# A change to a kernel

A Trainium2 kernel in raw Bass. Each change is traced through the code before it is run; then its result is given, and at the end why.

## The inputs

From the reference program:

~~~python
kernel_name = 'mk_gnn_resnorm_d4_gnn_r8_a44f54'
~~~

The reference program's inputs, by name, type and shape:

~~~text
x: float32 [6250, 128]
src: int32 [206250]
dst: int32 [206250]
edge_attr_64: float32 [206250, 64]
L0_gnn_W1: float32 [320, 128]
L0_gnn_b1: float32 [128]
L0_gnn_W2: float32 [128, 128]
L0_gnn_b2: float32 [128]
L0_gnn_U1: float32 [256, 128]
L0_gnn_c1: float32 [128]
L0_gnn_U2: float32 [128, 128]
L0_gnn_c2: float32 [128]
L0_gnn_gamma: float32 [128]
L0_gnn_beta: float32 [128]
L1_gnn_W: float32 [128, 128]
L1_gnn_att_src: float32 [4, 32]
L1_gnn_att_dst: float32 [4, 32]
L1_gnn_gat_bias: float32 [128]
L1_gnn_skip_W: float32 [128, 128]
L1_gnn_skip_b: float32 [128]
L1_gnn_ln_g: float32 [128]
L1_gnn_ln_b: float32 [128]
L2_gnn_W_src: float32 [128, 128]
L2_gnn_b_src: float32 [128]
L2_gnn_W_dst: float32 [128, 128]
L2_gnn_b_dst: float32 [128]
L2_gnn_W_val: float32 [128, 128]
L2_gnn_b_val: float32 [128]
L2_gnn_attn_l: float32 [4, 32]
L2_gnn_attn_r: float32 [4, 32]
L3_gnn_W: float32 [128, 128]
L3_gnn_att_src: float32 [8, 16]
L3_gnn_att_dst: float32 [8, 16]
L3_gnn_bias: float32 [128]
L3_gnn_gamma: float32 [128]
L3_gnn_beta: float32 [128]
~~~

## The kernel

This version passes the check below. Parts that the changes do not touch are left out, as marked.

~~~python
import concourse.bass as bass
from concourse import mybir
from contextlib import ExitStack
def gnn_program(nc, A, out):
    fp32 = mybir.dt.float32
    i32 = mybir.dt.int32
    ALU = mybir.AluOpType
    ACT = mybir.ActivationFunctionType
    AX = mybir.AxisListType
    P = 128
    N = out.shape[0]
    E = A["edge_attr_64"].shape[1]
    ED = A["edge_attr_64"].shape[0]
    K = A["src"].shape[2]
    CH = A["src"].shape[0]
    TILES = K * CH
    PAIRS = CH // 2
    PIECES = 4
    PIECE = TILES // PIECES
    WIN = 32
    BLK = 512
    NP = A["x"].shape[0]
    NBLK = NP // BLK
    Q = BLK // P
    GR = -(-K // 4)
    LAYERS = 4
    HEADS = [1, 4, 4, 8]
    HM = max(HEADS)
    BIG = float(2 ** 100)
# ... lines 30 to 32 left out
    def tiles_of(g):
        return min(4, K - 4 * g)
    ctx = ExitStack()
    with ctx:
        def sb(name, shape, dt=fp32):
            return ctx.enter_context(nc.sbuf_tensor(name, shape, dt))
        def sem(name):
            return ctx.enter_context(nc.semaphore(name))
        def pair(name):
            return [sem(f"{name}{b}") for b in range(2)]
        def dram(name, shape, dt=fp32):
            return nc.dram_tensor(name, shape, dt, kind="Internal").ap()
        width = [P] + [P + h for h in HEADS[1:]]
        rows = [dram(f"rows{l}", (NP, width[l])) for l in range(LAYERS)]
# ... lines 47 to 57 stand in the diff
        row_head = {h: sb(f"row_head{h}", [P, h]) for h in (4, 8)}
        row_tile = {h: sb(f"row_tile{h}", [P, K]) for h in (4, 8)}
# ... lines 60 to 65 stand in the diff
        join = sb("join", [HM, 2, 2, K])
        wtab = sb("wtab", [P, 2, K * P])
# ... lines 68 to 72 left out
        cdiag = sb("cdiag", [HM, HM * K])
        notfirst = sb("notfirst", [P, K])
# ... lines 75 to 92 stand in the diff
        rstd = sb("rstd", [P, Q])
        bnst = sb("bnst", [P, NBLK, 6])
# ... lines 95 to 97 left out
        w1e = sb("w1e", [ED, P])
# ... lines 99 to 116 left out
        cols = sb("cols", [P, len(COL)])
        skipb = sb("skipb", [P, 1])
# ... lines 119 to 133 stand in the diff
        tables_in = sem("edge_tables_stored")
        gathered = [pair(f"gathered_l{l}_") for l in range(LAYERS)]
        win_loaded = [pair(f"windows_loaded_l{l}_") for l in range(LAYERS)]
        idx_loaded = pair("indices_loaded")
        ef_loaded = pair("edge_features_loaded")
        brk_loaded = pair("breaks_loaded")
        messages = pair("messages_ready")
# ... lines 141 to 146 stand in the diff
        pre_added = pair("preactivation_added")
        hidden = sem("hidden_ready")
        sc_copied, sc_turned = sem("scores_copied"), sem("scores_turned")
# ... lines 150 to 152 left out
        cdiag_ready, carry_spread = sem("carry_diagonal_ready"), sem("carry_spread")
        dst_ready = pair("target_scores_ready")
        vec = sem("vector_score_step")
# ... lines 156 to 162 stand in the diff
        agg_in, agg_out, agg_copied = (sem(f"aggregate_{w}") for w in ("ready", "multiplied", "copied"))
# ... lines 164 to 169 stand in the diff
        new_ready, new_kept = sem("new_features_ready"), sem("new_features_kept")
        new_turned, new_copied = sem("new_features_turned"), sem("new_features_copied")
        tab_out, tab_ready, stored = sem("table_rows_multiplied"), sem("table_rows_ready"), sem("table_rows_stored")
# ... lines 173 to 175 left out
        N_BUILT = 10
        STEP_FIRST, STEP_ATT, STEP_TABLES, STEP_END = 1, 3, 13, 22
        VEC = 6
        def chunks(l, i, b):
# ... lines 180 to 185 stand in the diff
            return (l - 1) * PAIRS + i
        def blocks(layers, l, k):
            return NBLK * sum(m < l for m in layers) + k
# ... lines 189 to 193 left out
        def _(sp):
# ... lines 195 to 235 left out
            for l in range(LAYERS):
# ... lines 237 to 241 left out
                H = HEADS[l]
                with sp.Fori(0, PAIRS) as i:
                    for b in range(2):
                        t0 = (2 * i + b) * K
                        sp.wait_ge(gathered[l][b], 16 * K * i)
                        sp.dma_start(idx[:, b, :], A["src"][bass.ds(2 * i + b, 1), :, :]
# ... lines 248 to 254 stand in the diff
                            sp.wait_ge(messages[b], guses(l, i))
                            for h in range(H):
                                sp.dma_start(brk[h * K:(h + 1) * K, b, :],
                                             breaks[bass.ds(t0, K), :]).then_inc(brk_loaded[b], 16)
                            sp.dma_start(join[0:H, b, :, :], joins[:, bass.ds(t0, K)].unsqueeze(0)
                                         .to_broadcast([H, 2, K])).then_inc(brk_loaded[b], 16)
                        _, first = nc.values_load_multi_w_load_instructions(
                            base_i[0:1, bass.ds(t0, K)], engines=(sp.engine,), min_val=0, max_val=N,
# ... lines 263 to 272 stand in the diff
                             rowsof(new)).then_inc(final, 16)
            sp.wait_ge(new_ready, blocks(MID, 3, NBLK))
# ... lines 275 to 279 left out
        def _(pool):
# ... lines 281 to 302 left out
            def node_norms(l, k):
                for j in range(NORMS[l]):
                    pool.wait_ge(var_ready, norms_before(l, k) + j + 1)
                    nc.gpsimd.tensor_tensor(rstd[:, :], varn[:, :], minus_half[:, :], ALU.pow).then_inc(rstd_ready, 1)
            for l in range(LAYERS):
# ... lines 308 to 313 stand in the diff
                        if l == 0:
                            pool.wait_ge(summed[b], uses(l, i))
                        else:
# ... lines 317 to 323 stand in the diff
                                bass.IndirectOffsetOnAxis(idx[:, b, t:t + 1], 0)).then_inc(gathered[l][b], 16)
            pool.wait_ge(bn_var, 1)
            nc.gpsimd.tensor_tensor(bnsc[:, 0:1], bnsc[:, 0:1], minus_half[:, 0:1], ALU.pow).then_inc(bn_rstd, 1)
# ... lines 327 to 329 left out
        def _(pe):
# ... lines 331 to 334 left out
            for k in range(4):
                nc.tensor.matmul(ps_mT[:, k * P:(k + 1) * P], ones[0:1, :], rowv[0:1, k, :], start=True, stop=True)
# ... lines 337 to 350 stand in the diff
                    last = nc.tensor.transpose(dst[:, q * P:(q + 1) * P], src[:, q * P:(q + 1) * P], ident[:, :])
                last.then_inc(signal, 1)
            def node_block(l, k):
                pe.wait_ge(x_in, blocks(ALL, l, k) + 1)
# ... lines 355 to 360 stand in the diff
                    nc.tensor.matmul(pn_a, rowv[0:1, RW["L0_gnn_b2"], :], f2[0:1, :], start=False,
                                     stop=True).then_inc(agg_out, 1)
                    pe.wait_ge(old_copied, blocks(SOME, l, k) + 1)
# ... lines 364 to 377 left out
                if l < 3:
# ... lines 379 to 385 left out
                    for q in range(Q):
                        last = nc.tensor.matmul(pn_tab[:, q, 0:cw], xt[:, q * P:(q + 1) * P], w[:, :],
                                                start=True, stop=bias is None)
                        if bias is not None:
                            last = nc.tensor.matmul(pn_tab[:, q, 0:cw], ones[0:1, :], brow[0:1, bias, 0:cw],
# ... lines 391 to 393 left out
            def turn_membership(l, i, b):
                pe.wait_ge(memb_ready, chunks(l, i, b) + 1)
                pe.wait_ge(memb_copied, chunks(l, i, b))
                for g in range(GR):
                    n = tiles_of(g) * WIN
# ... lines 399 to 405 stand in the diff
                pe.wait_ge(win_loaded[l][b], 16 * K * (i + 1))
# ... lines 407 to 430 stand in the diff
                pe.wait_ge(sc_copied, g_ + 1)
                pe.wait_ge(run_ready, g_)
                nc.tensor.transpose(ps_t[:, 0:P], sflat[:, :], ident[:, :]).then_inc(sc_turned, 1)
                turn_membership(l, i, b)
                pe.wait_ge(last_masked, g_ + 1)
                nc.tensor.matmul(ps_last[0:H, :], lastm[:, 0:H], row_tile[H][:, :],
                                 start=True, stop=True).then_inc(last_ready, 1)
                pe.wait_ge(seg_all, g_ + 1)
# ... lines 439 to 446 stand in the diff
                for g in range(GR):
                    n = tiles_of(g)
                    last = nc.tensor.matmul(ps_e[:, O_DST + 4 * g * H:O_DST + (4 * g + n) * H],
                                            membT[0:n * WIN, g * P:(g + 1) * P],
                                            wtab[0:n * WIN, b, g * BLK:g * BLK + n * H], start=True, stop=True)
                last.then_inc(dst_ready[b], 1)
# ... lines 453 to 483 stand in the diff
        def _(act):
            act.wait_ge(loaded, 16 * N_LOADS)
            act.wait_ge(setup_copied, 1)
            def copy(dst, src):
                return nc.scalar.activation(dst, src, ACT.Copy)
            def node_block(l, k):
                n = blocks((l,), l, k)
                xk = xn[:, bass.ds(k * Q, Q), :]
                if l == -1:
                    act.wait_ge(new_turned, k)
# ... lines 494 to 499 stand in the diff
                    copy(xt, pn_t).then_inc(old_copied, 1)
# ... lines 501 to 505 left out
                if l == 1:
                    act.wait_ge(self_diff, n + 1)
                    nc.scalar.activation(share[:, 4 * BLK:6 * BLK], share[:, 4 * BLK:6 * BLK],
                                         ACT.Exp).then_inc(self_exp, 1)
# ... lines 510 to 516 stand in the diff
                    copy(xt, pn_t).then_inc(new_copied, 1)
                    if l >= 0:
                        copy(xk, rowsof(new)).then_inc(new_kept, 1)
                    act.wait_ge(tab_out, blocks(MORE, l, k) + 1)
                    act.wait_ge(stored, 32 * blocks(MORE, l, k))
                    cw = (w1 if l == -1 else wext[l + 1]).shape[1]
# ... lines 523 to 529 stand in the diff
                copy(membT[0:n, full:full + P], ps_mT[0:n, full:full + P]).then_inc(memb_copied, 1)
            def edge_mlp(l, i, b):
                c = chunks(l, i, b)
                copy_membership(l, i, b)
                for g in range(GR):
                    act.wait_ge(pre_added[g % 2], (GR // 2) * c + g // 2 + 1)
                    m = msg[:, b, 4 * g:4 * g + tiles_of(g), :]
                    nc.scalar.activation(m, m, ACT.Relu).then_inc(hidden, 1)
            def edge_attention(l, i, b):
                g_ = gchunks(l, i, b)
                H = HEADS[l]
                JH = K * H
                act.wait_ge(gathered[l][b], 16 * K * (i + 1))
                act.wait_ge(diff_ready, g_)
                copy(sflat[:, 0:JH].rearrange("p (h k) -> p h k", h=H),
                     G[:, b, :, P:P + H].rearrange("p k h -> p h k")).then_inc(sc_copied, 1)
                copy_membership(l, i, b)
                act.wait_ge(diff_ready, g_ + 1)
# ... lines 548 to 569 stand in the diff
        def _(dve):
            done = [0]
            def link(ins):
                done[0] += 1
                ins.then_inc(step, 1)
# ... lines 575 to 581 stand in the diff
            for k, (h, name) in enumerate(((4, "L1_gnn_att_src"), (4, "L1_gnn_att_dst"), (4, "L2_gnn_attn_l"),
# ... lines 583 to 585 left out
            for h in (4, 8):
                nc.vector.tensor_reduce(row_tile[h][:, :],
# ... lines 588 to 594 stand in the diff
            link(nc.vector.tensor_tensor(rel[:, :].rearrange("p (a n) -> p a n", a=PIECES),
# ... lines 596 to 606 left out
            last = share[0:1, TILES:2 * TILES]
# ... lines 608 to 614 left out
            link(nc.vector.tensor_scalar(single, single, 1.0, BIG, ALU.subtract, ALU.mult))
# ... lines 616 to 622 stand in the diff
                nc.vector.tensor_copy(wext[l][:, P:P + 2 * H].rearrange("p (a h) -> p a h", a=2),
                                      ps_e[:, k * HM:(k + 2) * HM].rearrange("p (a h) -> p a h", a=2)[:, :, 0:H])
# ... lines 625 to 630 stand in the diff
            nc.vector.tensor_copy(brow[0:1, 1, P:P + 8], ps_e[0:1, 64:72]).then_inc(setup_copied, 1)
            count = [0]
            def node_loop(l, steps, body):
                start = count[0]
                with dve.Fori(0, NBLK) as k:
                    count[0] = start + steps * k
                    made = [0]
                    def then(ins):
                        made[0] += 1
                        ins.then_inc(nvec, 1)
                        dve.wait_ge(nvec, start + steps * k + made[0])
                    body(l, k, then)
                    assert made[0] == steps, (l, made)
                count[0] = start + steps * NBLK
            norms = [0]
            def stretch(a):
                return a.unsqueeze(2).to_broadcast([P, Q, P])
            def layer_norm(then, src, dst):
# ... lines 649 to 655 stand in the diff
                nc.vector.tensor_scalar(varn[:, :], mv[:, :, 1], EPS_LN, None, ALU.add).then_inc(var_ready, 1)
# ... lines 657 to 660 left out
            def node_block(l, k, then):
# ... lines 662 to 676 stand in the diff
                if l == 1:
# ... lines 678 to 699 left out
                if l == 2:
                    then(ts(f1, a_wgt, 1e-30, None, ALU.max))
                    then(nc.vector.reciprocal(f1, f1))
                    dve.wait_ge(feat_turned, m)
# ... lines 704 to 710 stand in the diff
                    then(layer_norm(then, src, t3))
# ... lines 712 to 723 left out
                    dve.wait_ge(final, 16 * k)
# ... lines 725 to 735 stand in the diff
                w = win_iota[:, :].unsqueeze(1).to_broadcast([P, K, WIN])
                nc.vector.tensor_tensor(memb[:, b, :].rearrange("p (k w) -> p k w", k=K), r, w,
                                        ALU.is_equal).then_inc(memb_ready, 1)
            def edge_mlp(l, i, b):
                c = chunks(l, i, b)
                make_membership(l, i, b)
                dve.wait_ge(gathered[l][b], 16 * K * (i + 1))
                for g in range(GR):
                    n = tiles_of(g)
                    dve.wait_ge(pre_ready[g % 2], (GR // 2) * c + g // 2 + 1)
                    nc.vector.tensor_tensor(msg[:, b, 4 * g:4 * g + n, :], G[:, b, 4 * g:4 * g + n, 0:P],
                                            ps_pre[g % 2][:, 0:n * P].rearrange("p (k f) -> p k f", k=n),
                                            ALU.add).then_inc(pre_added[g % 2], 1)
            def edge_attention(l, i, b):
                g_ = gchunks(l, i, b)
                H = HEADS[l]
                JH = K * H
                tt, ts, stt = nc.vector.tensor_tensor, nc.vector.tensor_scalar, nc.vector.scalar_tensor_tensor
                v0 = VEC * g_
                tiles = bass.ds((2 * i + b) * K, K)
                make_membership(l, i, b)
                ts(notfirst[:, :], rel[:, tiles], 0.0, -BIG, ALU.not_equal, ALU.mult).then_inc(vec, 1)
                dve.wait_ge(brk_loaded[b], 16 * sum((HEADS[m] + 1) * PAIRS for m in range(1, l))
                            + 16 * (H + 1) * (i + 1))
                dve.wait_ge(sc_turned, g_ + 1)
                dve.wait_ge(seg_turned, g_)
                nc.vector.tensor_tensor_scan(segm[0:JH, :], brk[0:JH, b, :], ps_t[0:JH, 0:P], -BIG,
                                             ALU.add, ALU.max).then_inc(seg_fwd, 1)
                dve.wait_ge(seg_fwd, g_ + 1)
                dve.wait_ge(last_ready, g_)
                ts(lastm[0:JH, 0:H], row_head[H][0:JH, :], segm[0:JH, P - 1:P], None,
                   ALU.mult).then_inc(last_masked, 1)
                body = segm[0:JH, 0:P - 1][:, ::-1]
                nc.vector.tensor_tensor_scan(body, brk[0:JH, b, 1:P][:, ::-1], body, segm[0:JH, P - 1:P],
                                             ALU.add, ALU.max).then_inc(seg_all, 1)
            def edge_scores(l, i, b):
                g_ = gchunks(l, i, b)
                H = HEADS[l]
# ... lines 774 to 791 left out
                dst = ps_e[:, O_DST:O_DST + JH].rearrange("p (k h) -> p h k", h=H)
# ... lines 793 to 798 left out
                tt(s[2], s[1], ps_e[:, O_SEG:O_SEG + JH], ALU.max).then_inc(vec, 1)
# ... lines 800 to 807 stand in the diff
                dve.wait_ge(vec, v0 + 5)
# ... lines 809 to 814 left out
            def edge_messages(l, i, b):
                g_ = gchunks(l, i, b)
# ... lines 817 to 833 stand in the diff
                if l:
                    dve.wait_ge(fac_ready, gchunks(l, i, b) + 1)
# ... lines 836 to 865 stand in the diff
                    nc.vector.memset(wtab[:, :, :], 0.0).then_inc(wtab_clear, 1)
                if l:
# ... lines 868 to 884 stand in the diff
            left = N - (NBLK - 1) * BLK
            nth = [start]
            def then(ins):
# ... lines 888 to 894 stand in the diff
            then(nc.vector.tensor_tensor(bnsc[:, 0:1], bnsc[:, 0:1], col("L3_gnn_gamma"), ALU.mult))
# ... lines 896 to 902 left out
def kernel(**inputs):
# ... lines 904 to 906 left out
    P, K = 128, 13
# ... lines 908 to 910 left out
    chunks = -(-edges // (P * K))
# ... lines 912 to 919 left out
    dst = _lay(a["dst"], pad, n)
# ... lines 921 to 933 left out
~~~

## The check

Each version is built for the chip and then run in the instruction-level simulator with its race detector on. The run must end, and the outputs must be finite and agree with the reference within bounds. A version can fail by a data race, a semaphore race, a deadlock, NaN or inf, wrong values, a read of memory that it has not written, or a refusal by the build. The simulator fills memory that was never written with NaN and refuses most reads of bytes that still belong to an earlier tile.

## Change 1, to the kernel above

~~~diff
--- before.py
+++ after.py
@@ -47,11 +47,14 @@
         wins = [dram(f"wins{l}", (NP, P if l == 0 else HEADS[l])) for l in range(LAYERS)]
         breaks = dram("breaks", (TILES, P))
         joins = dram("joins", (2, TILES))
-        acc = sb("acc", [P, 3, NP])
+        acc = sb("acc", [P, NP])
+        hacc = sb("hacc", [WIN + HM, NP])
         xn = sb("xn", [P, NP // P, P])
         base_i = sb("base_i", [P, TILES], i32)
         rel = sb("rel", [P, TILES])
         ident = sb("ident", [P, P])
+        spread = sb("spread", [HM, 2, P])
+        masks = {4: sb("masks4", [P, 2, 4]), 8: sb("masks8", [P, 2, 8])}
         ones = sb("ones", [P, P])
         win_iota = sb("win_iota", [P, WIN])
         head_of = {4: sb("head4", [P, 4]), 8: sb("head8", [P, 8])}
@@ -60,6 +63,7 @@
         G = sb("G", [P, 2, K, ROW])
         idx = sb("idx", [P, 2, K], i32)
         msg = sb("msg", [P, 2, K, P])
+        prob = sb("prob", [P, 2, K * HM])
         memb = sb("memb", [P, 2, K * WIN])
         membT = sb("membT", [P, GR * P])
         brk = sb("brk", [P, 2, P])
@@ -75,18 +79,18 @@
         scores = sb("scores", [P, 3, K * HM])
         diff = sb("diff", [P, 2, K * HM])
         prow = sb("prow", [1, K * HM])
-        maxf = sb("maxf", [P, K * HM])
-        facm = sb("facm", [P, K * HM])
-        fac = sb("fac", [P, 2, K])
-        share = sb("share", [P, max(12 * BLK, 4 * TILES, 3 * K * P)])
-        ef = share[0:ED, 0:2 * K * P].rearrange("p (b n) -> p b n", b=2)
-        prob = share[:, 0:2 * K * P].rearrange("p (b n) -> p b n", b=2)
-        maxe = share[:, 2 * K * P:3 * K * P]
+        maxf = sb("maxf", [P, 2, K * HM])
+        facm = sb("facm", [P, 2, K * HM])
+        fac = sb("fac", [P, 2, 2, K])
+        share = sb("share", [P, max(12 * BLK, 4 * TILES)])
+        lhs = share[0:ED + WIN, 0:2 * K * P].rearrange("p (b n) -> p b n", b=2)
         xt, f1, f2, f3, f4, f5, feat, old, tmp, new = (share[:, k * BLK:(k + 1) * BLK] for k in range(10))
         tab = share[:, 10 * BLK:12 * BLK].rearrange("p (q n) -> p q n", q=Q)
         def rowsof(a):
             return a.rearrange("p (q f) -> p q f", q=Q)
+        hst = sb("hst", [HM, 2, BLK])
         minus_half = sb("minus_half", [P, Q])
+        paced = sb("paced", [1, 2])
         varn = sb("varn", [P, Q])
         stats = sb("stats", [P, Q, 6])
         mv = sb("mv", [P, Q, 2])
@@ -119,15 +123,17 @@
         def col(name):
             return cols[:, COL[name]:COL[name] + 1]
         ps = ctx.enter_context(nc.psum_tensor("ps", [P, 8, BLK], fp32))
-        ps_acc = [ps[:, 0:2, :], ps[:, 2:4, :]]
+        ps_msg, ps_wgt = [ps[:, 0, :], ps[:, 2, :]], [ps[:, 1, :], ps[:, 3, :]]
         ps_mT, ps_e, ps_t, ps_max = (ps[:, k, :] for k in (4, 5, 6, 7))
         ps_pre = [ps[:, 6, :], ps[:, 7, :]]
         O_DST, O_CAR, O_FAC, O_SEG = (k * K * HM for k in range(4))
         ps_last = ps[:, 6, 2 * P:2 * P + K]
         pn_tab = ps[:, 0:2, :].rearrange("p a n -> p (a n)").rearrange("p (q n) -> p q n", q=Q)
+        pn_max = ps[:, 0, :]
         pn_a, pn_b, pn_c, pn_d, pn_n, pn_t = (ps[:, k, :] for k in range(2, 8))
         loaded = sem("inputs_loaded")
         built = sem("constants_built")
+        norm_paced, gather_paced = sem("norm_paced"), sem("gather_paced")
         step = sem("vector_setup_step")
         setup_pe = sem("setup_products_ready")
         setup_copied = sem("setup_products_copied")
@@ -141,6 +147,7 @@
         memb_ready, memb_turned, memb_copied = (sem(f"membership_{w}") for w in ("ready", "turned", "copied"))
         summed = pair("window_sums_ready")
         added = pair("window_sums_added")
+        weighed = pair("window_weights_added")
         wtab_clear = sem("window_blocks_cleared")
         maxed = sem("window_maxima_kept")
         pre_ready = pair("preactivation_ready")
@@ -156,7 +163,7 @@
         diff_ready = sem("score_differences_ready")
         factor_ready, prob_ready = sem("carry_factors_ready"), sem("weights_ready")
         fac_spread, fac_masked, fac_ready = (sem(f"carry_factors_{w}") for w in ("spread", "masked", "by_feature"))
-        brkT_ready, maxf_ready, maxe_ready = sem("first_flags_turned"), sem("first_maxima_ready"), sem("maxima_widened")
+        brkT_ready, maxf_ready = sem("first_flags_turned"), sem("first_maxima_ready")
         nvec = sem("node_vector_step")
         x_in = sem("node_rows_copied")
         old_turned, old_copied = sem("old_features_turned"), sem("old_features_copied")
@@ -164,6 +171,8 @@
         hid_out, hid_ready, upd_out = sem("update_hidden_multiplied"), sem("update_hidden_ready"), sem("update_multiplied")
         self_out, self_diff, self_exp = (sem(f"self_loop_{w}") for w in ("products_ready", "differences_ready", "weights_ready"))
         var_ready, rstd_ready = sem("variances_ready"), sem("inverse_deviations_ready")
+        wide_out = sem("head_sums_spread")
+        bn_in, bn_wide, bn_done = sem("batch_head_sums_copied"), sem("batch_head_sums_spread"), sem("batch_block_ready")
         bn_var, bn_rstd = sem("batch_variance_ready"), sem("batch_inverse_deviation_ready")
         bn_ready = sem("batch_statistics_ready")
         feat_ready, feat_turned = sem("layer_output_ready"), sem("layer_output_turned")
@@ -180,6 +189,8 @@
             return l * CH + 2 * i + b
         def gchunks(l, i, b):
             return (l - 1) * CH + 2 * i + b
+        def is_last(i, b):
+            return isinstance(i, int) and i == PAIRS - 1 and b == 1
         def uses(l, i):
             return l * PAIRS + i
         def guses(l, i):
@@ -248,7 +259,7 @@
                                      .rearrange("o p k -> p (o k)")).then_inc(idx_loaded[b], 16)
                         if l == 0:
                             sp.wait_ge(summed[b], uses(l, i))
-                            sp.dma_start(ef[:, b, :], A["edge_attr_64"][:, bass.ds(t0 * P, K * P)]).then_inc(
+                            sp.dma_start(lhs[0:ED, b, :], A["edge_attr_64"][:, bass.ds(t0 * P, K * P)]).then_inc(
                                 ef_loaded[b], 16)
                         else:
                             sp.wait_ge(dst_ready[b], guses(l, i))
@@ -263,10 +274,11 @@
                             skip_runtime_bounds_check_because="targets are node numbers")
                         for t in range(K):
                             g, q = t // 4, t % 4
-                            w = P if l == 0 else H
-                            o = g * BLK + q * w
-                            sp.dma_start(wtab[WIN * q:WIN * (q + 1), b, o:o + w],
-                                         wins[l][bass.ds(first[t], WIN), :]).then_inc(win_loaded[l][b], 16)
+                            if l == 0:
+                                dst = wtab[ED:ED + WIN, b, t * P:(t + 1) * P]
+                            else:
+                                dst = wtab[WIN * q:WIN * (q + 1), b, g * BLK + q * H:g * BLK + (q + 1) * H]
+                            sp.dma_start(dst, wins[l][bass.ds(first[t], WIN), :]).then_inc(win_loaded[l][b], 16)
             with sp.Fori(0, NBLK - 1) as k:
                 sp.wait_ge(new_ready, blocks(MID, 3, k) + 1)
                 sp.dma_start(out[bass.ds(k * BLK, BLK), :].rearrange("(q p) c -> p q c", p=P),
@@ -308,6 +320,7 @@
                 if l:
                     with pool.Fori(0, NBLK) as k:
                         node_norms(l - 1, k)
+                pool.wait_ge(stored, 32 * NBLK * (l + 1))
                 with pool.Fori(0, PAIRS) as i:
                     for b in range(2):
                         pool.wait_ge(idx_loaded[b], 16 * (uses(l, i) + 1))
@@ -317,7 +330,9 @@
                             pool.wait_ge(messages[b], guses(l, i))
                             if l == 1:
                                 pool.wait_ge(summed[b], PAIRS)
-                        pool.wait_ge(stored, 32 * NBLK * (l + 1))
+                        pool.wait_ge(gather_paced, chunks(l, i, b))
+                        nc.gpsimd.tensor_tensor(paced[0:1, 1:2], minus_half[0:1, 0:1], minus_half[0:1, 0:1],
+                                                ALU.add).then_inc(gather_paced, 1)
                         for t in range(K):
                             nc.gpsimd.indirect_dma_start(
                                 G[:, b, t, 0:width[l]], None, rows[l],
@@ -337,14 +352,17 @@
             pe.wait_ge(step, STEP_FIRST)
             for k in range(PIECES):
                 last = nc.tensor.matmul(ps[:, k, 0:PIECE], ones[0:1, :],
-                                        acc[0:1, 0, k * PIECE:(k + 1) * PIECE], start=True, stop=True)
+                                        acc[0:1, k * PIECE:(k + 1) * PIECE], start=True, stop=True)
             last.then_inc(setup_pe, 1)
             pe.wait_ge(step, STEP_ATT)
             for k, (w, h) in enumerate(((0, 4), (0, 4), (1, 4), (2, 4), (3, 8), (3, 8))):
                 nc.tensor.matmul(ps_e[:, k * HM:k * HM + h], wT[:, w, :], att[:, k, 0:h], start=True, stop=True)
             nc.tensor.matmul(ps_e[0:1, 64:68], col("L2_gnn_b_src"), att[:, 2, 0:4], start=True, stop=True)
             nc.tensor.matmul(ps_e[0:1, 68:72], col("L2_gnn_b_dst"), att[:, 3, 0:4],
-                             start=True, stop=True).then_inc(setup_pe, 1)
+                             start=True, stop=True)
+            for k, h in enumerate((4, 8)):
+                last = nc.tensor.transpose(ps[0:h, 6 + k, 0:P], head_of[h][:, :], ident[:, :])
+            last.then_inc(setup_pe, 1)
             pe.wait_ge(setup_copied, 1)
             def turn(dst, src, signal):
                 for q in range(Q):
@@ -355,6 +373,13 @@
                 if l in SOME:
                     turn(pn_t, old, old_turned)
                 n = blocks((l,), l, k)
+                if l in (0, 1, 2):
+                    H = HEADS[l]
+                    sp_ = ones[0:1, :] if l == 0 else spread[0:H, 0, :]
+                    last = nc.tensor.matmul(pn_n, sp_, hst[0:H, 0, :], start=True, stop=True)
+                    if l == 1:
+                        last = nc.tensor.matmul(pn_max, sp_, hst[0:H, 1, :], start=True, stop=True)
+                    last.then_inc(wide_out, 1)
                 if l == 0:
                     pe.wait_ge(agg_in, n + 1)
                     nc.tensor.matmul(pn_a, w2[:, :], f1, start=True, stop=False)
@@ -399,7 +424,7 @@
                     last = nc.tensor.transpose(ps_mT[0:n, g * P:(g + 1) * P],
                                                memb[:, b, g * P:g * P + n], ident[:, :])
                 last.then_inc(memb_turned, 1)
-            def edge_mlp(l, i, b):
+            def front_mlp(l, i, b):
                 c = chunks(l, i, b)
                 turn_membership(l, i, b)
                 pe.wait_ge(ef_loaded[b], 16 * (i + 1))
@@ -407,24 +432,24 @@
                 pe.wait_ge(memb_copied, c + 1)
                 for g in range(GR):
                     pe.wait_ge(pre_added[g % 2], (GR // 2) * c + g // 2)
-                    n = tiles_of(g)
-                    nc.tensor.matmul(ps_pre[g % 2][:, 0:n * P], membT[0:n * WIN, g * P:(g + 1) * P],
-                                     wtab[0:n * WIN, b, g * BLK:g * BLK + n * P], start=True, stop=False)
-                    for q in range(n):
-                        t = 4 * g + q
-                        last = nc.tensor.matmul(ps_pre[g % 2][:, q * P:(q + 1) * P], ef[:, b, t * P:(t + 1) * P],
-                                                w1e[:, :], start=False, stop=q == n - 1)
+                    for q in range(tiles_of(g)):
+                        t = slice((4 * g + q) * P, (4 * g + q + 1) * P)
+                        last = nc.tensor.matmul(ps_pre[g % 2][:, q * P:(q + 1) * P], lhs[:, b, t],
+                                                wtab[0:ED + WIN, b, t], start=True, stop=True)
                     last.then_inc(pre_ready[g % 2], 1)
+            def sums_mlp(l, i, b):
+                c = chunks(l, i, b)
                 pe.wait_ge(added[b], K * uses(l, i))
+                pe.wait_ge(weighed[b], K * uses(l, i))
                 for t in range(K):
                     if t % 4 == 0:
                         pe.wait_ge(hidden, GR * c + t // 4 + 1)
                     m = memb[:, b, t * WIN:(t + 1) * WIN]
                     o = slice(t * WIN, (t + 1) * WIN)
-                    nc.tensor.matmul(ps_acc[b][:, 0, o], msg[:, b, t, :], m, start=True, stop=True)
-                    last = nc.tensor.matmul(ps_acc[b][:, 1, o], ones[:, :], m, start=True, stop=True)
+                    nc.tensor.matmul(ps_msg[b][:, o], msg[:, b, t, :], m, start=True, stop=True)
+                    last = nc.tensor.matmul(ps_wgt[b][0:1, o], ones[:, 0:1], m, start=True, stop=True)
                 last.then_inc(summed[b], 1)
-            def edge_attention(l, i, b):
+            def front_attention(l, i, b):
                 g_ = gchunks(l, i, b)
                 H = HEADS[l]
                 JH = K * H
@@ -439,8 +464,6 @@
                 pe.wait_ge(fac_masked, g_)
                 nc.tensor.transpose(ps_e[:, O_SEG:O_SEG + P], segm[:, :], ident[:, :]).then_inc(seg_turned, 1)
                 if l == 1:
-                    pe.wait_ge(brk_loaded[b], 16 * (H + 1) * (i + 1))
-                    pe.wait_ge(maxed, K * (2 * i + b))
                     nc.tensor.transpose(ps_max[:, 0:P], brk[:, b, :], ident[:, :]).then_inc(brkT_ready, 1)
                 pe.wait_ge(memb_copied, chunks(l, i, b) + 1)
                 pe.wait_ge(win_loaded[l][b], 16 * K * (i + 1))
@@ -453,31 +476,61 @@
                 pe.wait_ge(cdiag_ready, g_ + 1)
                 nc.tensor.matmul(ps_e[:, O_CAR:O_CAR + JH], ones[0:H, :], cdiag[0:H, 0:JH],
                                  start=True, stop=True).then_inc(carry_spread, 1)
+            def spread_factors(l, i, b):
+                g_ = gchunks(l, i, b)
+                JH = K * HEADS[l]
                 pe.wait_ge(factor_ready, g_ + 1)
                 nc.tensor.matmul(ps_e[:, O_FAC:O_FAC + JH], ones[0:1, :], prow[0:1, 0:JH],
                                  start=True, stop=True).then_inc(fac_spread, 1)
+            def sums_attention(l, i, b):
+                H = HEADS[l]
                 pe.wait_ge(added[b], K * uses(l, i))
+                pe.wait_ge(weighed[b], K * uses(l, i))
                 pe.wait_ge(messages[b], guses(l, i) + 1)
                 if l == 1:
-                    pe.wait_ge(maxe_ready, 2 * i + b + 1)
+                    pe.wait_ge(maxf_ready, 2 * i + b + (1 if is_last(i, b) else 2))
+                    if is_last(i, b):
+                        pe.wait_ge(maxed, K * (CH - 1))
                 for t in range(K):
                     m = memb[:, b, t * WIN:(t + 1) * WIN]
                     o = slice(t * WIN, (t + 1) * WIN)
-                    f = slice(t * P, (t + 1) * P)
-                    nc.tensor.matmul(ps_acc[b][:, 0, o], msg[:, b, t, :], m, start=True, stop=True)
-                    last = nc.tensor.matmul(ps_acc[b][:, 1, o], prob[:, b, f], m, start=True, stop=True)
+                    heads = slice(t, t + (H - 1) * K + 1, K)
+                    nc.tensor.matmul(ps_msg[b][:, o], msg[:, b, t, :], m, start=True, stop=True)
+                    last = nc.tensor.matmul(ps_wgt[b][0:H, o], prob[:, b, heads], m, start=True, stop=True)
                     if l == 1:
-                        last = nc.tensor.matmul(ps_max[:, o], maxe[:, f], m, start=True, stop=True)
+                        last = nc.tensor.matmul(ps_max[0:H, o], maxf[:, b, heads], m, start=True, stop=True)
                 last.then_inc(summed[b], 1)
+            def front(l, i, b):
+                (front_attention if l else front_mlp)(l, i, b)
+            def sums(l, i, b):
+                (sums_attention if l else sums_mlp)(l, i, b)
+            def factors(l, i, b):
+                if l:
+                    spread_factors(l, i, b)
             for l in range(LAYERS):
                 with pe.Fori(0, NBLK) as k:
                     node_block(l - 1, k)
-                with pe.Fori(0, PAIRS) as i:
-                    for b in range(2):
-                        (edge_mlp if l == 0 else edge_attention)(l, i, b)
+                front(l, 0, 0)
+                with pe.Fori(0, PAIRS - 1) as i:
+                    factors(l, i, 0)
+                    front(l, i, 1)
+                    sums(l, i, 0)
+                    factors(l, i, 1)
+                    front(l, i + 1, 0)
+                    sums(l, i, 1)
+                factors(l, PAIRS - 1, 0)
+                front(l, PAIRS - 1, 1)
+                sums(l, PAIRS - 1, 0)
+                factors(l, PAIRS - 1, 1)
+                sums(l, PAIRS - 1, 1)
                 pe.wait_ge(added[1], K * uses(l + 1, 0))
+                pe.wait_ge(weighed[1], K * uses(l + 1, 0))
                 if l == 1:
                     pe.wait_ge(maxed, K * CH)
+            with pe.Fori(0, NBLK) as k:
+                pe.wait_ge(bn_in, k + 1)
+                nc.tensor.matmul(pn_n, spread[0:HM, 1, :], hst[:, 0, :], start=True, stop=True).then_inc(bn_wide, 1)
+            pe.wait_ge(bn_ready, 1)
             with pe.Fori(0, NBLK) as k:
                 node_block(3, k)
         @block.scalar
@@ -494,6 +547,10 @@
                     copy(rowsof(new), xk).then_inc(x_in, 1)
                 else:
                     act.wait_ge(new_ready, blocks(MID, l, k))
+                    if l < 3:
+                        for c in range(2 if l == 1 else 1):
+                            copy(hst[0:HEADS[l], c, :],
+                                 hacc[c * WIN:c * WIN + HEADS[l], bass.ds(k * BLK, BLK)])
                     copy(rowsof(old), xk).then_inc(x_in, 1)
                 if l in SOME:
                     act.wait_ge(old_turned, blocks(SOME, l, k) + 1)
@@ -510,7 +567,7 @@
                 if l == 3:
                     act.wait_ge(bn_ready, 1)
                     act.wait_ge(feat_turned, blocks(MID, l, k))
-                    nc.scalar.activation(feat, acc[:, 0, bass.ds(k * BLK, BLK)], ACT.Relu,
+                    nc.scalar.activation(feat, acc[:, bass.ds(k * BLK, BLK)], ACT.Relu,
                                          bias=bnsc[:, 1:2], scale=bnsc[:, 0:1]).then_inc(feat_ready, 1)
                 if l < 3:
                     act.wait_ge(new_turned, blocks(MORE, l, k) + 1)
@@ -523,7 +580,15 @@
                     copy(tab[:, :, 0:cw], pn_tab[:, :, 0:cw]).then_inc(tab_ready, 1)
             def copy_membership(l, i, b):
                 act.wait_ge(memb_turned, chunks(l, i, b) + 1)
-                act.wait_ge(summed[1 - b], uses(l, i) + b)
+                if l == 0:
+                    act.wait_ge(pre_ready[1], (GR // 2) * chunks(l, i, b))
+                    for t in range(K):
+                        q = t % 4
+                        last = copy(lhs[ED:ED + WIN, b, t * P:(t + 1) * P],
+                                    ps_mT[q * WIN:(q + 1) * WIN, (t // 4) * P:(t // 4 + 1) * P])
+                    last.then_inc(memb_copied, 1)
+                    return
+                act.wait_ge(dst_ready[1 - b], guses(l, i) + b)
                 full = (K // 4) * P
                 copy(membT[:, 0:full], ps_mT[:, 0:full])
                 n = tiles_of(GR - 1) * WIN
@@ -548,22 +613,22 @@
                 act.wait_ge(fac_spread, g_)
                 nc.scalar.activation(prow[0:1, 0:JH], diff[0:1, 1, 0:JH], ACT.Exp).then_inc(factor_ready, 1)
                 act.wait_ge(summed[b], uses(l, i))
-                d = diff[:, 0, 0:JH].rearrange("p (h k) -> p k h", h=H)
-                nc.scalar.activation(prob[:, b, :].rearrange("p (k h c) -> p k h c", k=K, h=H),
-                                     d.unsqueeze(3).to_broadcast([P, K, H, P // H]), ACT.Exp).then_inc(prob_ready, 1)
-                if l == 1:
-                    act.wait_ge(maxf_ready, 2 * i + b + 1)
-                    m = maxf[:, 0:JH].rearrange("p (h k) -> p k h", h=H)
-                    copy(maxe.rearrange("p (k h c) -> p k h c", k=K, h=H),
-                         m.unsqueeze(3).to_broadcast([P, K, H, P // H])).then_inc(maxe_ready, 1)
+                nc.scalar.activation(prob[:, b, 0:JH], diff[:, 0, 0:JH], ACT.Exp).then_inc(prob_ready, 1)
             for l in range(LAYERS):
                 act.wait_ge(added[1], K * uses(l, 0))
+                act.wait_ge(weighed[1], K * uses(l, 0))
+                if l == 2:
+                    act.wait_ge(maxed, K * CH)
                 with act.Fori(0, NBLK) as k:
                     node_block(l - 1, k)
                 with act.Fori(0, PAIRS) as i:
                     for b in range(2):
                         (edge_mlp if l == 0 else edge_attention)(l, i, b)
             act.wait_ge(added[1], K * uses(LAYERS, 0))
+            act.wait_ge(weighed[1], K * uses(LAYERS, 0))
+            with act.Fori(0, NBLK) as k:
+                act.wait_ge(bn_wide, k)
+                copy(hst[:, 0, :], hacc[0:HM, bass.ds(k * BLK, BLK)]).then_inc(bn_in, 1)
             with act.Fori(0, NBLK) as k:
                 node_block(3, k)
         @block.vector
@@ -575,7 +640,7 @@
                 dve.wait_ge(step, done[0])
             dve.wait_ge(loaded, 16 * N_LOADS)
             dve.wait_ge(built, N_BUILT)
-            first = acc[0:1, 0, 0:TILES]
+            first = acc[0:1, 0:TILES]
             link(nc.vector.tensor_copy(first, base_i[0:1, :]))
             assert done[0] == STEP_FIRST
             nc.vector.tensor_copy(rel[:, :], base_i[:, :])
@@ -588,7 +653,12 @@
                                         ident[:, 0:K * h].rearrange("p (h k) -> p k h", h=h), AX.X, ALU.add)
             nc.vector.tensor_tensor(skipb[:, :], col("L1_gnn_gat_bias"), col("L1_gnn_skip_b"), ALU.add)
             nc.vector.memset(brow[:, :, :], 0.0)
-            link(nc.vector.memset(wtab[:, :, :], 0.0))
+            nc.vector.tensor_copy(wtab[0:ED, :, :].rearrange("p b (k n) -> p (b k) n", k=K),
+                                  w1e[:, :].unsqueeze(1).to_broadcast([ED, 2 * K, P]))
+            for h in (4, 8):
+                nc.vector.tensor_copy(masks[h][:, 0, :], head_of[h][:, :])
+                nc.vector.tensor_copy(masks[h][:, 1, :], ident[:, 0:h])
+            link(nc.vector.memset(hacc[:, :], 0.0))
             dve.wait_ge(setup_pe, 1)
             nc.vector.tensor_copy(wT[:, :, :].rearrange("p a n -> p (a n)"), ps_t)
             nc.vector.tensor_copy(bc[:, :, :].rearrange("p a n -> p (a n)"), ps_mT)
@@ -616,7 +686,7 @@
             link(nc.vector.tensor_scalar(cont, cont, 1.0, BIG, ALU.subtract, ALU.mult))
             link(nc.vector.memset(notfirst[:, :], 0.0))
             assert done[0] == STEP_TABLES, done
-            link(nc.vector.memset(acc[:, :, :], 0.0))
+            link(nc.vector.memset(acc[:, :], 0.0))
             dve.wait_ge(setup_pe, 2)
             for l, k in ((1, 0), (2, 2), (3, 4)):
                 H = HEADS[l]
@@ -625,6 +695,8 @@
             nc.vector.tensor_copy(wexp[:, :, :].rearrange("p a (h c) -> p a h c", h=4),
                                   ps_e[:, 0:2 * HM].rearrange("p (a h) -> p a h", a=2)[:, :, 0:4]
                                   .unsqueeze(3).to_broadcast([P, 2, 4, P // 4]))
+            for k, h in enumerate((4, 8)):
+                nc.vector.tensor_copy(spread[0:h, k, :], ps[0:h, 6 + k, 0:P])
             nc.vector.tensor_copy(brow[0:1, 0, P:2 * P], rowv[0:1, RW["L0_gnn_b1"], :])
             nc.vector.tensor_copy(brow[0:1, 1, 0:P], rowv[0:1, RW["L2_gnn_b_val"], :])
             dve.wait_ge(tables_in, 48)
@@ -649,7 +721,8 @@
                 for q in range(Q):
                     o = nc.vector.bn_stats(stats[:, q, :], src[:, q, :])
                 then(o)
-                dve.wait_ge(built, N_BUILT)
+                dve.wait_ge(norm_paced, norms[0])
+                nc.vector.tensor_copy(paced[0:1, 0:1], minus_half[0:1, 0:1]).then_inc(norm_paced, 1)
                 for q in range(Q):
                     o = nc.vector.bn_aggr(mv[:, q, :], stats[:, q, :])
                 then(o)
@@ -662,15 +735,17 @@
                 tt, ts, stt = nc.vector.tensor_tensor, nc.vector.tensor_scalar, nc.vector.scalar_tensor_tensor
                 norms[0] = norms_before(l, k)
                 d = bass.ds(k * BLK, BLK)
-                a_sum, a_wgt, a_max = (acc[:, c, d] for c in range(3))
+                a_sum, a_wgt, a_max = acc[:, d], pn_n, pn_max
                 n = blocks((l,), l, k)
                 m = blocks(MID, l, k)
+                if l < 3:
+                    dve.wait_ge(wide_out, blocks((0, 1, 2), l, k) + 1)
                 if l == 0:
                     then(ts(f5, a_wgt, 1.0, None, ALU.max))
                     then(nc.vector.reciprocal(f5, f5))
                     dve.wait_ge(agg_out, n)
                     then(tt(f1, a_sum, f5, ALU.mult))
-                    ts(f2[0:1, :], acc[0:1, 1, d], 1.0, None, ALU.min).then_inc(agg_in, 1)
+                    ts(f2[0:1, :], a_wgt[0:1, :], 1.0, None, ALU.min).then_inc(agg_in, 1)
                     dve.wait_ge(upd_out, n + 1)
                     dve.wait_ge(feat_turned, m)
                     stt(feat, pn_c, col("L0_gnn_c2"), xt, ALU.add, ALU.add).then_inc(feat_ready, 1)
@@ -704,7 +779,8 @@
                     tt(feat, a_sum, f1, ALU.mult).then_inc(feat_ready, 1)
                 dve.wait_ge(feat_turned, m + 1)
                 if l < 3:
-                    ts(acc[:, 0:2, d], acc[:, 0:2, d], 0.0, None, ALU.mult)
+                    ts(acc[:, d], acc[:, d], 0.0, None, ALU.mult)
+                    ts(hacc[0:HM, d], hacc[0:HM, d], 0.0, None, ALU.mult)
                 src, t3 = rowsof(pn_n), rowsof(tmp)
                 dve.wait_ge(x_in, blocks(ALL, l, k) + 1)
                 if l in SOME:
@@ -725,11 +801,12 @@
                 layer_norm(then, t3, rowsof(new)).then_inc(new_ready, 1)
             def batch_sums(l, k, then):
                 d = bass.ds(k * BLK, BLK)
-                then(nc.vector.tensor_scalar(f1, acc[:, 1, d], 1e-16, 1e-30, ALU.add, ALU.max))
+                dve.wait_ge(bn_wide, k + 1)
+                then(nc.vector.tensor_scalar(f1, pn_n, 1e-16, 1e-30, ALU.add, ALU.max))
                 then(nc.vector.reciprocal(f1, f1))
-                then(nc.vector.tensor_tensor(f1, acc[:, 0, d], f1, ALU.mult))
-                then(nc.vector.tensor_scalar(acc[:, 0, d], f1, col("L3_gnn_bias"), None, ALU.add))
-                then(nc.vector.bn_stats(bnst[:, bass.ds(k, 1), :].rearrange("p o s -> p (o s)"), acc[:, 0, d]))
+                then(nc.vector.tensor_tensor(f1, acc[:, d], f1, ALU.mult))
+                then(nc.vector.tensor_scalar(acc[:, d], f1, col("L3_gnn_bias"), None, ALU.add))
+                then(nc.vector.bn_stats(bnst[:, bass.ds(k, 1), :].rearrange("p o s -> p (o s)"), acc[:, d]))
             def make_membership(l, i, b):
                 dve.wait_ge(summed[b], uses(l, i))
                 r = rel[:, bass.ds((2 * i + b) * K, K)].unsqueeze(2).to_broadcast([P, K, WIN])
@@ -800,8 +877,7 @@
                 dve.wait_ge(vec, v0 + 4)
                 if l == 1:
                     dve.wait_ge(brkT_ready, 2 * i + b + 1)
-                    dve.wait_ge(maxe_ready, 2 * i + b)
-                    stt(maxf[:, 0:JH], ps_max[:, 0:JH], -1.0 / BIG, s[2], ALU.mult, ALU.mult).then_inc(maxf_ready, 1)
+                    stt(maxf[:, b, 0:JH], ps_max[:, 0:JH], -1.0 / BIG, s[2], ALU.mult, ALU.mult).then_inc(maxf_ready, 1)
                     dve.wait_ge(maxf_ready, 2 * i + b + 1)
                 s12 = scores[:, 1:3, 0:JH].rearrange("p a (h k) -> p a h k", h=H)
                 tt(s12, s12, dst.unsqueeze(1).to_broadcast([P, 2, H, K]), ALU.add).then_inc(vec, 1)
@@ -817,17 +893,24 @@
                 H = HEADS[l]
                 JH = K * H
                 dve.wait_ge(prob_ready, g_ + 1)
-                nc.vector.tensor_tensor(msg[:, b, :, :], G[:, b, :, 0:P],
-                                        prob[:, b, :].rearrange("p (k f) -> p k f", k=K),
+                nc.vector.tensor_tensor(msg[:, b, :, :].rearrange("p k (h c) -> p k h c", h=H),
+                                        G[:, b, :, 0:P].rearrange("p k (h c) -> p k h c", h=H),
+                                        prob[:, b, 0:JH].rearrange("p (h k) -> p k h", h=H).unsqueeze(3)
+                                        .to_broadcast([P, K, H, P // H]),
                                         ALU.mult).then_inc(messages[b], 1)
+            def edge_factors(l, i, b):
+                g_ = gchunks(l, i, b)
+                H = HEADS[l]
+                JH = K * H
                 dve.wait_ge(fac_spread, g_ + 1)
-                fm = facm[:, 0:JH].rearrange("p (h k) -> p h k", h=H)
                 dve.wait_ge(fac_ready, g_)
-                nc.vector.tensor_tensor(fm, ps_e[:, O_FAC:O_FAC + JH].rearrange("p (h k) -> p h k", h=H),
-                                        head_of[H][:, :].unsqueeze(2).to_broadcast([P, H, K]),
+                nc.vector.tensor_tensor(facm[:, :, 0:JH].rearrange("p a (h k) -> p a h k", h=H),
+                                        ps_e[:, O_FAC:O_FAC + JH].rearrange("p (h k) -> p h k", h=H)
+                                        .unsqueeze(1).to_broadcast([P, 2, H, K]),
+                                        masks[H][:, :, :].unsqueeze(3).to_broadcast([P, 2, H, K]),
                                         ALU.mult).then_inc(fac_masked, 1)
                 dve.wait_ge(fac_masked, g_ + 1)
-                nc.vector.tensor_reduce(fac[:, b, :], facm[:, 0:JH].rearrange("p (h k) -> p k h", h=H),
+                nc.vector.tensor_reduce(fac[:, b, :, :], facm[:, :, 0:JH].rearrange("p a (h k) -> p a k h", h=H),
                                         AX.X, ALU.add).then_inc(fac_ready, 1)
             def add_sums(l, i, b):
                 dve.wait_ge(summed[b], uses(l, i) + 1)
@@ -836,30 +919,41 @@
                 _, first = nc.values_load_multi_w_load_instructions(
                     base_i[0:1, bass.ds((2 * i + b) * K, K)], engines=(dve.engine,), min_val=0, max_val=N,
                     skip_runtime_bounds_check_because="targets are node numbers")
+                H = HEADS[l]
                 for t in range(K):
-                    if t:
-                        dve.wait_ge(added[b], K * uses(l, i) + t)
+                    def after(done):
+                        if t:
+                            dve.wait_ge(done[b], K * uses(l, i) + t)
+                        else:
+                            dve.wait_ge(done[1 - b], K * (uses(l, i) + b))
+                    w = slice(t * WIN, (t + 1) * WIN)
+                    d = bass.ds(first[t], WIN)
+                    node, wgt = acc[:, d], hacc[0:H, d]
+                    after(added)
+                    if l == 0:
+                        nc.vector.tensor_tensor(node, node, ps_msg[b][:, w], ALU.add).then_inc(added[b], 1)
                     else:
-                        dve.wait_ge(added[1 - b], K * (uses(l, i) + b))
-                    w = slice(t * WIN, (t + 1) * WIN)
-                    node = acc[:, 0:2, bass.ds(first[t], WIN)]
+                        nc.vector.scalar_tensor_tensor(node, node, fac[:, b, 0, t:t + 1], ps_msg[b][:, w],
+                                                       ALU.mult, ALU.add).then_inc(added[b], 1)
+                    after(weighed)
                     if l == 0:
-                        nc.vector.tensor_tensor(node, node, ps_acc[b][:, :, w], ALU.add).then_inc(added[b], 1)
+                        nc.vector.tensor_tensor(wgt, wgt, ps_wgt[b][0:H, w], ALU.add).then_inc(weighed[b], 1)
                     else:
-                        nc.vector.scalar_tensor_tensor(node, node, fac[:, b, t:t + 1], ps_acc[b][:, :, w],
-                                                       ALU.mult, ALU.add).then_inc(added[b], 1)
+                        nc.vector.scalar_tensor_tensor(wgt, wgt, fac[0:H, b, 1, t:t + 1], ps_wgt[b][0:H, w],
+                                                       ALU.mult, ALU.add).then_inc(weighed[b], 1)
                     if l == 1:
                         dve.wait_ge(maxed, K * (2 * i + b) + t)
-                        nc.vector.tensor_copy(acc[:, 2, bass.ds(first[t], WIN)], ps_max[:, w]).then_inc(maxed, 1)
+                        nc.vector.tensor_copy(hacc[WIN:WIN + H, d], ps_max[0:H, w]).then_inc(maxed, 1)
             def front(l, i, b):
                 if l == 0:
                     edge_mlp(l, i, b)
                 else:
                     edge_attention(l, i, b)
-            def back(l, i, b):
-                if l:
                     edge_scores(l, i, b)
                     edge_messages(l, i, b)
+            def factors(l, i, b):
+                if l:
+                    edge_factors(l, i, b)
             STEPS = {0: 13, 1: 19, 2: 6, 3: 5}
             for l in range(LAYERS):
                 if l in (1, 3):
@@ -868,17 +962,17 @@
                     node_loop(l - 1, STEPS[l - 1], node_block)
                     nc.vector.memset(runmax[:, :], -BIG).then_inc(run_kept, 1)
                 front(l, 0, 0)
-                back(l, 0, 0)
                 with dve.Fori(0, PAIRS - 1) as i:
+                    factors(l, i, 0)
                     front(l, i, 1)
                     add_sums(l, i, 0)
-                    back(l, i, 1)
+                    factors(l, i, 1)
                     front(l, i + 1, 0)
                     add_sums(l, i, 1)
-                    back(l, i + 1, 0)
+                factors(l, PAIRS - 1, 0)
                 front(l, PAIRS - 1, 1)
                 add_sums(l, PAIRS - 1, 0)
-                back(l, PAIRS - 1, 1)
+                factors(l, PAIRS - 1, 1)
                 add_sums(l, PAIRS - 1, 1)
             node_loop(3, 5, batch_sums)
             start = count[0]
@@ -888,7 +982,7 @@
                 nth[0] += 1
                 ins.then_inc(nvec, 1)
                 dve.wait_ge(nvec, nth[0])
-            then(nc.vector.bn_stats(bnst[:, NBLK - 1, :], acc[:, 0, (NBLK - 1) * BLK:N]))
+            then(nc.vector.bn_stats(bnst[:, NBLK - 1, :], acc[:, (NBLK - 1) * BLK:N]))
             then(nc.vector.bn_aggr(bnmv[:, :], bnst[:, :, :].rearrange("p k s -> p (k s)")))
             nc.vector.tensor_scalar(bnsc[:, 0:1], bnmv[:, 1:2], EPS_LN, None, ALU.add).then_inc(bn_var, 1)
             dve.wait_ge(bn_rstd, 1)
~~~

### Trace

1. The diff, hunk by hunk.
- `acc` shrinks to `[P, NP]`. `hacc [40, NP]`, `spread`, `masks`, `prob [P,2,104]`, `hst [8,2,BLK]` and `paced` are new. `maxf`, `facm` and `fac` grow. `lhs` is a view of `share` on partitions 0 to ED+31.
- PSUM: `ps_msg` takes banks 0 and 2, `ps_wgt` banks 1 and 3, and `pn_max` bank 0. `pn_n` stays bank 6.
- Semaphores: `norm_paced`, `gather_paced`, `weighed`, `wide_out`, `bn_in`, `bn_wide` and `bn_done` are new. `maxe_ready` goes.
- SP: edge features go into `lhs[0:ED]`, layer 0 windows into `wtab[ED:ED+WIN]`.
- Pool: the `stored` wait moves out of the loop and a paced add is put in.
- PE: head transposes at setup, per-head sums, a software pipeline (front, sums, factors), head-sum spreading into `pn_n`, and a batch loop before `node_block(3, k)`.
- ACT: membership into `lhs`, narrow `prob`, `hst` copies, a batch loop.
- DVE: node sums from `pn_n` and `pn_max`, split adds, `edge_factors`, a new order.

2. Setup. Do the transposes into banks 6 and 7 overwrite unread data? PE waits `STEP_ATT` = 3 first, while DVE's `wT` copy from `ps_t` (bank 6) is issued ahead of the third link. `spread[0:h, k, :]` is copied after `setup_pe` reaches 2 and before the `setup_copied` increment, for which PE waits. `hacc` is zeroed by the second link and `wtab[0:ED]` is filled before it. All first reads are covered.

3. Layer 0 product. With K = 13, GR = 4. Tile t uses `lhs[:, b, t]` with ED+32 rows against the same rows of `wtab`: the edge rows meet `w1e`, the 32 membership rows meet the window. ACT copies rows `q*WIN` of `ps_mT`; tile 12 has q = 0, g = 3, which the 32-row transpose wrote. The reuse guard is `act.wait_ge(pre_ready[1], (GR // 2) * chunks(l, i, b))`; `ps_pre[1]` takes g = 1 and 3, so two increments a chunk, and chunk c waits 2c. PE waits `memb_copied` at c+1, with one increment a chunk. Each product is complete with `start=True`, so cleared bits in the bank do no harm.

4. Pipeline in layers 1 to 3: can it deadlock? PE runs front(0,0), then for i: factors(i,0), front(i,1), sums(i,0), factors(i,1), front(i+1,0), sums(i,1). DVE runs its fronts, factors and adds in a matching order. For layer 1, sums(0,0) needs `maxf_ready` 2, from DVE front(0,1), whose products PE issued just before. ACT for (0,1) waits `fac_spread` 1, from factors(0,0), already issued. A middle trip, sums(i,1), needs 2i+3, given by front(i+1,0). The last, sums(PAIRS-1,1), needs CH and `maxed` K*(CH-1), both from work DVE does before add_sums(PAIRS-1,1). No cycle appears.

5. The removed wait on `maxed` before the `brk` transpose into `ps_max`: does the transpose strike maxima not yet read? PE first waits `seg_all` at g_+1, incremented by DVE in front(i+1,0), after add_sums(i,0) in DVE's queue. The Trainium skill gives VectorE a strict FIFO queue. The `brk` load is covered too, since DVE waits `brk_loaded` before that scan.

6. `ps_e` bank 5: front waits `fac_masked` at g_ before the segment transpose, and DVE's edge_factors of the prior chunk gives it. `membT` reuse waits `dst_ready[1 - b]` at `guses(l, i) + b`, the prior chunk's last read. `prob[:, b]` waits `summed[b]`. `heads` picks t, t+13, ..., H columns of the (h k) layout, matching the DVE broadcast. `masks[:, 1]` is the identity, so `fac[h, b, 1, t]` is head h's factor.

7. Window sums: `weighed` has K increments a chunk, like `added`, and PE waits both before rewriting banks 0 to 3. The adds alternate over b through `after`. ACT before node layers waits both, and `maxed` K*CH for layer 1's maxima.

8. Pacing. `gather_paced` is waited at the chunk count and gets one increment a chunk. `norm_paced` waits `norms[0]`, set from `norms_before`; the diff shows the `for q` loop directly after `def layer_norm`, so nothing increments it earlier within the call. The two engines write different words of `paced`.

9. Node blocks 0 to 2. ACT copies `hst`, then increments `x_in`; PE waits `x_in`, writes `pn_n`, increments `wide_out`; DVE waits that. Can PE rewrite `pn_n` for block k+1 while DVE still reads block k? ACT starts the next block with `act.wait_ge(new_ready, blocks(MID, l, k))`, which DVE gives at the end of block k, and PE hangs on the `x_in` after it. That closes it. Layer 1's uses of `a_wgt` and `a_max` are in lines left out, so whether one instruction there would take two PSUM inputs cannot be read.

10. The batch loop has the same shape, so the same question applies. ACT: `act.wait_ge(bn_wide, k)`, then `copy(hst[:, 0, :], ...)` with `bn_in`. PE: `pe.wait_ge(bn_in, k + 1)`, then the matmul into `pn_n` with `bn_wide`. DVE: `dve.wait_ge(bn_wide, k + 1)`, then `tensor_scalar(f1, pn_n, ...)`.
Trip k = 0: ACT waits 0, copies, `bn_in` = 1; PE writes `pn_n`, `bn_wide` = 1; DVE may begin reading `pn_n`.
Trip k = 1: ACT waits `bn_wide` 1, already met by PE, copies, `bn_in` = 2; PE waits 2 and writes `pn_n` again.
Nothing on this path comes from DVE.

11. Is there another order from DVE to PE or ACT here? `then` increments `nvec`, which neither loop waits for. `bn_done`, named `batch_block_ready`, is declared but no printed line increments or waits on it, and both new loops are printed whole. `bn_ready` is waited only after PE's loop. `hst` itself is safe through `bn_wide`; `pn_n` is a single bank with no reader-to-writer edge. The `Fori(0, NBLK - 1)` loop beside separate handling of the last block implies several blocks. So the matmul of block k+1 is unordered with DVE's read of block k, in the same bank and quadrants. The Trainium skill's PSUM page has a TensorE write against a VectorE read there as a collision, not arbitrated.

12. Weighing. Pipeline, reuse counts and shapes close. The certain fault is the missing DVE-to-PE order on `pn_n` in the batch loop; the missing edge exists on every schedule, and PE and ACT together need only a copy and a matmul, while DVE does five waited steps a block. It is forecast to show as a data race on PSUM bank 6, ahead of any wrong values. The layer 1 lines left out are a lesser, unseen risk.

Verdict before the run: it fails with a data race (chance of passing: 5 in 100).

### Result

The version failed with a data race.

~~~text
PsumBankConflict: PSUM bank conflict (core 0): PE WRITE(ps) and the earlier DVE READ(ps) both use PSUM bank 6, partitions 0-31, and nothing orders them: the earlier instruction is DVE instruction #23285 and engine PE is only synchronized with DVE instructions through #23284.
Prior Instruction I-7800 : DVE TensorScalarPtr wait:S[batch_head_sums_spread]>=R[DVE_tmp_7797] out=[dt.float32@share_set+512:[[6448, 128], [1, 512]]] in=[dt.float32@ps_set+3072:[[4096, 128], [1, 512]], 0.0000000000000001, 0.000000000000000000000000000001] op0=AluOpType.add reverse0=False op1=AluOpType.max reverse1=False apply_transpose=False is_tensor_scalar_addr=False is_scalar_tensor_tensor=False is_tensor_tensor_scan=False negate_second_output=False  update:S[node_vector_step]++1
Current Instruction I-2972 :  PE Matmult wait:S[batch_head_sums_copied]>=R[PE_tmp_2969] out=[dt.float32@ps_set+3072:[[4096, 128], [1, 512]]] in=[dt.float32@hst_set:[[1024, 8], [1, 512]], dt.float32@spread_set+128:[[256, 8], [1, 128]]] start_tensor_calc=True stop_tensor_calc=True tile_size=(32, 128) tile_position=(0, 0)  update:S[batch_head_sums_spread]++1
~~~

## Trying a fix

Steps 10 and 11 found it: PE I-2972 writes bank 6 while DVE #23285 (I-7800) reads `pn_n`; PE is synchronized only through #23284. PE must wait for that read; the otherwise unused `bn_done` can report it, replacing that instruction's `nvec` step.

~~~diff
--- before.py
+++ after.py
@@ -530,4 +530,5 @@
             with pe.Fori(0, NBLK) as k:
                 pe.wait_ge(bn_in, k + 1)
+                pe.wait_ge(bn_done, k)
                 nc.tensor.matmul(pn_n, spread[0:HM, 1, :], hst[:, 0, :], start=True, stop=True).then_inc(bn_wide, 1)
             pe.wait_ge(bn_ready, 1)
@@ -803,5 +804,6 @@
                 d = bass.ds(k * BLK, BLK)
                 dve.wait_ge(bn_wide, k + 1)
-                then(nc.vector.tensor_scalar(f1, pn_n, 1e-16, 1e-30, ALU.add, ALU.max))
+                nc.vector.tensor_scalar(f1, pn_n, 1e-16, 1e-30, ALU.add, ALU.max).then_inc(bn_done, 1)
+                dve.wait_ge(bn_done, k + 1)
                 then(nc.vector.reciprocal(f1, f1))
                 then(nc.vector.tensor_tensor(f1, acc[:, d], f1, ALU.mult))
@@ -975,5 +977,5 @@
                 factors(l, PAIRS - 1, 1)
                 add_sums(l, PAIRS - 1, 1)
-            node_loop(3, 5, batch_sums)
+            node_loop(3, 4, batch_sums)
             start = count[0]
             left = N - (NBLK - 1) * BLK
~~~

PE block k waits for k completed reads, and DVE block k waits for that matmul, so neither runs ahead and block 0 starts freely. The four remaining `then` calls match the new count, and `start = count[0]` carries it on. DVE still waits before reading `f1`. The main risk is a left-out line that relies on five steps, or a fault in the statistics or the last node block that the stopped run hid; both look smaller than the cured fault. Chance of passing: 85 in 100.

The patched version passed the check.

The run confirms that the `bn_done` wait closes the reported conflict and that four counted steps suit `node_loop`; the patched version was not run on a chip. The patch cures the fault: PE waits for the read itself. It gives up only the overlap of one block's head-sum matmul with DVE's read of the block before. The entry `3: 5` in `STEPS` stays, and no printed line uses it.

## Why change 1 failed

The rule comes from the message, and the Trainium skill's PSUM page agrees: two engines on one bank and quadrant must be ordered. Before the change, `batch_sums` took the weights from `acc[:, 1, d]` in SBUF and the batch loop had no matmul, so no such order was needed.

A chip would be exposed too: the PSUM page describes an overlap as `PSUM_COLLISION` with wrong read data, and a later overwrite is equally unguarded (not run).

The trace in hindsight. Steps 10 and 11 decided it, and they hold: the message bears out the engines, the bank and the missing edge. Step 11 inferred several blocks from the loop shapes; a matmul meeting an earlier DVE read in this loop settles that. Step 2's link count and step 9's doubt about layer 1's `a_wgt` and `a_max` rest on left-out lines; the patched version leaves those lines unchanged and passed the simulator. The pipeline counts of steps 3 and 4 match the printed lines: 2 increments of `pre_ready[1]` a chunk, and `maxf_ready` at 2i + 3 for `sums(i,1)` in a middle trip.

To carry over. When a change moves an operand into one PSUM bank that a loop rewrites, check that the writer waits, directly or through other engines' waits, on a semaphore raised by the last reader, or by a later compute instruction or drain on its engine, and not only on one that the writer itself raised. A declared semaphore that nothing increments may point to a missing edge.
